# A change to a kernel

A Trainium2 kernel in raw Bass. Each change is traced through the code before it is run; then its result is given, and at the end why.

## The inputs

From the reference program:

~~~python
kernel_name = 'mk_gnn_resnorm_d2_gnn_r8_81a827'
~~~

The reference program's inputs, by name, type and shape:

~~~text
x: float32 [6250, 128]
src: int32 [100000]
dst: int32 [100000]
edge_attr_128: float32 [100000, 128]
edge_type_100: int32 [100000]
L0_gnn_fc_w: float32 [512, 128]
L0_gnn_attn: float32 [100, 4, 128]
L1_gnn_W: float32 [128, 128]
L1_gnn_b: float32 [128]
L1_gnn_a1_w: float32 [128]
L1_gnn_a1_b: float32 [1]
L1_gnn_a2_w: float32 [128]
L1_gnn_a2_b: float32 [1]
~~~

## The kernel

This version passes the check below. Parts that the changes do not touch are left out, as marked.

~~~python
from contextlib import ExitStack
import concourse.bass as bass
from concourse import mybir
ALU = mybir.AluOpType
ACT = mybir.ActivationFunctionType
AX = mybir.AxisListType
F32 = mybir.dt.float32
BF16 = mybir.dt.bfloat16
I32 = mybir.dt.int32
U16 = mybir.dt.uint16
F16 = mybir.dt.float16
P = 128
N = 6250
E = 100000
NP = P * -(-N // P)
BN = 122
BMUL, BSHIFT = 2149, 18
NS = -(-N // BN)
NX = NS * BN
# ... lines 20 to 25 stand in the diff
EP = G0 * GE
T0 = G0 * TG
HALF = T0 // 2
G1 = 8 * -(-(G0 + NS) // 8)
G1_LEAST = 8 * -(-G0 // 8)
T1 = G1 * TG
W = 64
NREL, NH = 100, 4
D4 = NH * P
SLOTS = 4
S1 = 8
LAG = 3
AHEAD = 5
HROW = P + 2
HX = P + 3
OROW = P + 1
BIG = 1.0e30
SLOPE0, SLOPE1, EPS = 0.2, 0.01, 1e-5
J = 32
# ... lines 45 to 47 left out
CH = -(-T1 // P)
TS = CH * P * P
TRASH = 2 * TS
# ... lines 51 to 57 stand in the diff
        def sem(name):
            return ctx.enter_context(nc.semaphore(name))
        def sems(name, n):
            return [sem(f"{name}{i}") for i in range(n)]
        base_dram = nc.dram_tensor("base_dram", (2, G0), I32).ap()
        table = nc.dram_tensor("sorted_edges", (TRASH + NS * J, 1), F32).ap()
        h_dram = nc.dram_tensor("h_rows", (NX, HROW), F32).ap()
        loc_dram = nc.dram_tensor("sorted_sources", (TS // GE, GE), BF16).ap()
        iota_i = sb("iota_i", [P, 2 * P], I32)
        iota_row = sb("iota_row", [P, P])
        iota_ci = sb("iota_ci", [P, 1], I32)
        iota_col = sb("iota_col", [P, 1])
        neg_col = sb("neg_col", [P, 1])
        ident = sb("ident", [P, P])
# ... lines 72 to 77 left out
        eps_col = sb("eps_col", [P, 1])
# ... lines 79 to 81 left out
        wt_sb = sb("wt_sb", [P, HX])
        b_rep = sb("b_rep", [P, HX])
        a_rep = sb("a_rep", [P, 2, P])
        a_col = sb("a_col", [P, 2])
        ab_rep = sb("ab_rep", [P, 2])
# ... lines 87 to 101 left out
        first = sb("first", [NS, 1])
# ... lines 103 to 107 left out
        tot_i = sb("tot_i", [NS, 1], I32)
        n_live = sb("n_live", [P, 1])
        more_groups = sb("more_groups", [P, 1], I32)
# ... lines 111 to 116 stand in the diff
        arena = sb("arena", [P, NS * T0 // 2])
# ... lines 118 to 123 stand in the diff
        accT = sb("accT", [P, max(NP + W, NX)])
        stats = sb("stats", [BN, NS, 6])
        mv = sb("mv", [BN, NS, 2])
# ... lines 127 to 133 stand in the diff
        rel_oh = sb("rel_oh", [NREL, 2, GE], BF16)
        xg = sb("xg", [P, SLOTS, TG, HROW])
        pks = sb("pks", [P, SLOTS, TG], I32)
# ... lines 137 to 153 left out
        dm = sb("dm", [P, 4])
# ... lines 155 to 158 left out
        ss = rank_pay[:, :, :].rearrange("p a k -> p (a k)")[:, 0:CH * P].bitcast(I32)
# ... lines 160 to 165 left out
        tab = w_flat[:, 0:2 * CH * P].rearrange("p (s k) -> p s k", s=2)
        tab_sum = e_sb[:, :, :, :].rearrange("p s u k -> p (s u k)")[:, 0:CH * P]
# ... lines 168 to 177 left out
        loc_i = y_high[:, 0:CH * P].bitcast(I32)
        loc_b = hs[:, :, :].rearrange("p a k -> p (a k)")[:, GE:GE + CH * P // 2].bitcast(BF16)
# ... lines 180 to 187 left out
        ssf = y_high[:, 0:CH * P]
        s1_rest = accT[:, 0:G1]
        both = z_flat[:, 0:CH * P].bitcast(I32)
        msg_flat = msg[:, :, :, :].rearrange("p s u k -> p (s u k)")
        blk_f, live = [msg_flat[:, j * G1:(j + 1) * G1] for j in range(2)]
# ... lines 193 to 195 left out
        before = accT[0:NS, 2 * GE:2 * GE + T0]
# ... lines 197 to 199 left out
        off = e_sb[:, 1, :, :].rearrange("p u k -> p (u k)").bitcast(F16)[:, 0:T0]
# ... lines 201 to 211 stand in the diff
        s_const = sem("s_const")
# ... lines 213 to 227 left out
        n_rs = sem("n_rs")
        fin_act = sem("fin_act")
        fin_dve = sem("fin_dve")
        s_picked = sem("s_picked")
        s_pk = sem("s_pk")
        e_in = sems("e_in", SLOTS)
        rel_in = sems("rel_in", 2)
        xg_in = sems("xg_in", SLOTS)
        sc_in = sems("sc_in", SLOTS)
# ... lines 237 to 242 left out
        r_done = sem("r_done")
# ... lines 244 to 250 stand in the diff
        pk_ready = sem("pk_ready")
# ... lines 252 to 269 left out
        meet_turn = sem("meet_turn")
# ... lines 271 to 282 stand in the diff
        h_out = sem("h_out")
# ... lines 284 to 289 left out
        g_in = sems("g_in", S1)
        i1_ready = sem("i1_ready")
        s1_ready = sem("s1_ready")
        s_loc = sem("s_loc")
        loc_out = sem("loc_out")
# ... lines 295 to 307 left out
        h_scaled = sem("h_scaled")
# ... lines 309 to 314 stand in the diff
            return eng.value_load(passes[0:1, 0:1], min_val=1, max_val=MAX_PASSES)
# ... lines 316 to 318 left out
        def meet(eng, p):
            eng.sem_inc(pass_end, 1)
            eng.wait_ge(pass_go, p + 1)
            eng.sem_inc(meet_turn, 1)
        block = ctx.enter_context(nc.Block())
        @block.sync
        def _(sp):
            sp.dma_start(src_i[:, :], src_pg).then_inc(s_load, 16)
# ... lines 327 to 334 left out
            for j, (col, bias) in enumerate(((a2, a2b), (a1, a1b))):
                sp.dma_start(a_col[:, j:j + 1], col.rearrange("(k o) -> k o", o=1)).then_inc(s_load, 16)
                sp.dma_start(ab_rep[:, j:j + 1],
                             bias.rearrange("(o k) -> o k", o=1).to_broadcast([P, 1])).then_inc(s_load, 16)
# ... lines 339 to 344 left out
            sp.wait_ge(s_fillm, 1)
# ... lines 346 to 351 stand in the diff
                    sp.wait_ge(f_done, 2 * (g - SLOTS + 1))
                sp.dma_start(e_sb[:, k % SLOTS, :, :],
                             e[bass.ds(g * P, P), :].rearrange("p (u k) -> p u k", u=TG)).then_inc(e_in[k % SLOTS], 16)
                if k >= 2 or not lead:
                    sp.wait_ge(rel_absd, g - 1)
                sp.dma_start(rel_sb[:, k % 2, :],
                             rel_g[bass.ds(g, 1), :].to_broadcast([NREL, GE])).then_inc(rel_in[k % 2], 16)
            with sp.Fori(0, pass_count(sp)) as p:
# ... lines 360 to 364 left out
                for k in range(SLOTS):
                    sp.wait_ge(sc_in[k], PASS_SC * (p + 1))
                    sp.sem_inc(sp_turn, 1)
                sp.wait_ge(pass_end, 4)
# ... lines 369 to 417 stand in the diff
            pool.iota(iota_i[:, :], pattern=[[1, 2 * P]], base=0, channel_multiplier=0).then_inc(s_iota, 1)
            pool.iota(iota_ci[:, :], pattern=[[0, 1]], base=0, channel_multiplier=1).then_inc(s_iota, 1)
            pool.wait_ge(s_filled, 16)
            def group(g, k, lead):
# ... lines 422 to 424 left out
                pool.sem_inc(pool_turn, 1)
# ... lines 426 to 437 left out
            with pool.Fori(0, pass_count(pool)) as p:
# ... lines 439 to 448 left out
                for k in range(SLOTS):
# ... lines 450 to 456 stand in the diff
                    pool.wait_ge(o_done, g - S1 + 1)
                pool.sem_inc(pool_turn, 1)
# ... lines 459 to 461 left out
            more = group_count(pool)
# ... lines 463 to 468 left out
        def _(act):
# ... lines 470 to 476 left out
            def relation(g, k, lead):
# ... lines 478 to 480 left out
                nc.scalar.activation(rel_abs[:, :], rel_sb[:, k % 2, :], ACT.Abs,
                                     bias=neg_col[0:NREL, :]).then_inc(rel_absd, 1)
# ... lines 483 to 485 left out
                nc.scalar.activation(rel_oh[:, k % 2, :], rel_abs[:, :], ACT.Relu, bias=1.0,
                                     scale=-1.0).then_inc(rel_ready, 1)
# ... lines 488 to 492 left out
            def blocks(g, k, lead):
                if k >= 2 or not lead:
                    act.wait_ge(r_done, g - 1)
                for u in range(TG):
                    ins = nc.scalar.activation(boh[:, k % 2, u, :],
# ... lines 498 to 517 left out
            with act.Fori(0, pass_count(act)) as p:
# ... lines 519 to 529 left out
                act.wait_ge(rel_ready, G0)
# ... lines 531 to 542 stand in the diff
                    act.wait_ge(g_in[k], 16 * TG + (g - k - S1) * 8)
                nc.scalar.activation(idx1[:, k, :], sd[:, bass.ds(g * TG, TG)], ACT.Copy).then_inc(i1_ready, 1)
            def block_s1(g, k, lead):
                if not lead:
                    act.wait_ge(sm_done, g - S1 + 1)
                nc.scalar.activation(mparts[:, k, 0, :], s1_parts[:, bass.ds(g, 1), :].rearrange("p o c -> p (o c)"),
                                     ACT.Copy).then_inc(s1_ready, 1)
            def penalty(g, k, lead):
# ... lines 551 to 553 left out
                nc.scalar.activation(pen[:, k % 2, :], mT[:, k % 2, :], ACT.Identity, bias=neg_big[:, :],
                                     scale=BIG).then_inc(pen_ready, 1)
            def decays(g, k, lead):
                act.wait_ge(m_ready, g + 1)
                if k >= 4 or not lead:
                    act.wait_ge(st_ready, g - 3)
                nc.scalar.activation(decay[:, k % 4:k % 4 + 1], dm[:, k % 4:k % 4 + 1], ACT.Exp).then_inc(decay_ready, 1)
# ... lines 561 to 565 left out
            def scale(g, k, lead):
                act.wait_ge(pr_ready, g + 1)
# ... lines 568 to 574 stand in the diff
                    probs(g - 1, (k - 1) % S1, lead)
                    scale(g - 1, (k - 1) % S1, lead)
                    decays(g - 1, (k - 1) % S1, lead)
            more = group_count(act)
            tail = act.snap(more + (G1_LEAST - S1))
# ... lines 580 to 594 left out
            for k in range(S1):
                if k < S1 - AHEAD:
                    idx(tail + (k + AHEAD), k + AHEAD, False)
                    block_s1(tail + (k + AHEAD), k + AHEAD, False)
                step1(tail + k, k, False, k == S1 - 1)
# ... lines 600 to 613 stand in the diff
                pe.wait_ge(s_oh, q + 1)
                for hf in range(2):
                    mm = pe.matmul(WP[hf][0:NS, 0:HALF], sel[:, NS - 1 - q:2 * NS - 1 - q],
                                   onehot[:, q, hf * HALF:(hf + 1) * HALF], start=(q == 0), stop=(q == NS - 1))
            mm.then_inc(s_cnt, 1)
            pe.wait_ge(s_pad, 1)
            pe.matmul(EPS_T[0:NS, 0:1], tri[0:NS, 0:NS], pad_f[:, :], start=True, stop=True).then_inc(s_bb, 1)
            pe.wait_ge(s_long, 1)
            pe.matmul(AP_[:, 0:NS], ones[0:NS, :], long_diag[:, :], start=True, stop=True).then_inc(s_longd, 1)
            pe.wait_ge(s_ge, 1)
            pe.wait_ge(s_passes, 1)
            pe.matmul(AP_[:, 0:G1], ones[0:NS, :], ge[:, :], start=True, stop=True).then_inc(s_bb, 1)
            pe.wait_ge(s_tb, 1)
            for q in range(NS):
                if q >= 2:
                    pe.wait_ge(s_picked, q - 1)
                for hf in range(2):
                    pe.matmul(FP[q % 2][:, hf, 0:HALF], tri_b[:, :], onehot[:, q, hf * HALF:(hf + 1) * HALF],
                              start=True, stop=False)
                    mm = pe.matmul(FP[q % 2][:, hf, 0:HALF], ident_b[:, q:q + 1].to_broadcast([P, P]),
                                   off[:, hf * HALF:(hf + 1) * HALF], start=False, stop=True)
# ... lines 635 to 640 stand in the diff
                if u == 0:
# ... lines 642 to 644 left out
                mm = pe.matmul(FP[u // 2][:, u % 2, :], e_sb[:, k, u, :], fc_sb[:, :],
                               start=True, stop=True)
                if u % 2 == 1:
                    mm.then_inc(f_done, 1)
# ... lines 649 to 652 left out
                for j in range(3):
                    mm = pe.matmul(WP[u % 2][:, :], rel_oh[:, k % 2, u * P:(u + 1) * P], at_p[:, j, :],
                                   start=(j == 0), stop=(j == 2))
                mm.then_inc(w_done, 1)
            def aggregate(g, k, lead):
# ... lines 658 to 661 left out
                for u in range(TG):
                    mm = pe.matmul(AP_[:, 0:W], msg[:, k % 2, u, :], doh[:, k % 2, u, :], start=(u == 0),
                                   stop=(u == TG - 1))
                mm.then_inc(agg_done, 1)
            def compact(g, k, lead):
# ... lines 667 to 670 left out
                for u in range(TG):
                    mm = pe.matmul(EPS_T[0:NS, 0:J], boh[:, k % 2, u, :], joh[:, k % 2, u, :],
# ... lines 673 to 682 left out
            with pe.Fori(0, pass_count(pe)) as p:
# ... lines 684 to 689 left out
                aggregate(G0 - 1, SLOTS - 1, False)
# ... lines 691 to 722 stand in the diff
            pe.wait_ge(l1_ready, 1)
            def rows(g, k, lead):
# ... lines 725 to 727 left out
                for u in range(TG):
                    mm = pe.matmul(FP[k % 2][:, 0, u * P:(u + 1) * P], hg[k][:, u, P + 1:P + 2].to_broadcast([P, P]),
                                   ident[:, :], start=True, stop=True)
                mm.then_inc(rows_done, 1)
            def back(g, k, lead):
# ... lines 733 to 736 left out
                for u in range(TG):
                    mm = pe.matmul(EPS_T[:, u * 2 * PARTS3:(u + 1) * 2 * PARTS3], mT[:, k % 2, u * P:(u + 1) * P],
                                   mparts[:, k, :, :].rearrange("p c a -> p (c a)"), start=True, stop=True)
                mm.then_inc(sm_done, 1)
            def attend(g, k, lead):
# ... lines 742 to 745 left out
                for u in range(TG):
                    mm = pe.matmul(AP_[:, 0:P + 1], spots[k % 4][:, u, :], hg[k][:, u, 0:P + 1],
# ... lines 748 to 768 left out
        def _(dve):
            v = nc.vector
            steps = [0]
            def link(ins):
                steps[0] += 1
                ins.then_inc(dve_step, 1)
                dve.wait_ge(dve_step, steps[0])
# ... lines 776 to 788 left out
            link(v.tensor_copy(iota_col[:, :], iota_ci[:, :]))
            v.tensor_scalar(neg_col[:, :], iota_col[:, :], -1.0, None, ALU.mult)
            v.tensor_scalar(trash[:, :], iota_col[0:NS, :], float(J), float(TRASH), ALU.mult, ALU.add)
# ... lines 792 to 800 stand in the diff
            v.tensor_tensor(bas_f[:, 1, :], bas_f[:, 1, :], bas_f[:, 0, :], ALU.subtract).then_inc(s_basef, 1)
            link(v.tensor_scalar(bk_i[:, :], src_i[:, :], BMUL, None, ALU.mult))
            link(v.tensor_scalar(bk_i[:, :], bk_i[:, :], BSHIFT, None, ALU.arith_shift_right))
            link(v.tensor_copy(bk_b[:, :], bk_i[:, :]))
            for q in range(NS):
                v.tensor_scalar(onehot[:, q, :], bk_b[:, :], float(q), None, ALU.is_equal).then_inc(s_oh, 1)
# ... lines 807 to 846 left out
            v.tensor_scalar(shift[:, :], passes[:, :], float(J), float(J), ALU.mult, ALU.subtract).then_inc(s_passes, 1)
            dve.wait_ge(s_passes, 1)
            link(v.scalar_tensor_tensor(first[:, :], first[:, :], shift[0:NS, 0:1], trash[:, :], ALU.add, ALU.subtract))
# ... lines 850 to 855 stand in the diff
            dve.wait_ge(s_bb, 2)
            link(v.tensor_copy(blk_f[:, :], AP_[:, 0:G1]))
            v.tensor_scalar(bg[:, :], blk_f[0:NS, :], iota_col[0:NS, 0:1], None, ALU.is_equal)
# ... lines 859 to 864 stand in the diff
            link(v.tensor_scalar(more_groups[:, :], n_live[:, :], float(S1 - 1), None, ALU.add))
            link(v.tensor_scalar(more_groups[:, :], more_groups[:, :], S1.bit_length() - 1, S1.bit_length() - 1,
                                 ALU.arith_shift_right, ALU.logical_shift_left))
            v.tensor_scalar(more_groups[:, :], more_groups[:, :], G1_LEAST, None, ALU.subtract).then_inc(s_count, 1)
            for q in range(NS):
# ... lines 870 to 872 left out
                v.copy_predicated(pos[q % 2].rearrange("p (a c) -> p a c", a=2),
                                  onehot[:, q, :].bitcast(U16).rearrange("p (a c) -> p a c", a=2),
                                  FP[q % 2][:, :, 0:HALF]).then_inc(s_picked, 1)
            dve.wait_ge(s_picked, NS)
            v.scalar_tensor_tensor(rank[:, :], pos[0], shift[:, 0:1], pos[1], ALU.subtract, ALU.add)
            dve.wait_ge(s_wa, 1)
            v.memset(wt_sb[:, P:P + 1], 0.0)
# ... lines 880 to 890 stand in the diff
                    dve.wait_ge(agg_done, g - 1)
                v.tensor_tensor(doh[:, k % 2, :, :],
                                iota_row[:, 0:W].rearrange("p (o w) -> p o w", o=1).to_broadcast([P, TG, W]),
                                dloc[:, bass.ds(g * TG, TG)].rearrange("p (u o) -> p u o", o=1)
                                .to_broadcast([P, TG, W]), ALU.is_equal).then_inc(doh_ready, 1)
            def records(g, k, lead):
                if not (lead and k < 2):
                    dve.wait_ge(r_done, g - 1)
                v.tensor_tensor(joh[:, k % 2, :, :], iota_row[:, 0:J].rearrange("p (o w) -> p o w", o=1)
                                .to_broadcast([P, TG, J]),
                                rank[:, bass.ds(g * TG, TG)].rearrange("p (u o) -> p u o", o=1)
                                .to_broadcast([P, TG, J]), ALU.is_equal).then_inc(joh_ready, 1)
# ... lines 903 to 954 left out
            with dve.Fori(0, pass_count(dve)) as p:
# ... lines 956 to 966 left out
                v.tensor_scalar(dloc[:, :], dloc[:, :], float(W), None, ALU.subtract).then_inc(win_step, 1)
                v.tensor_scalar(base_rep, base_rep, W, NP, ALU.add, ALU.min).then_inc(win_step, 1)
                dve.wait_ge(joh_ready, G0)
                dve.wait_ge(r_copied, 2 * G0)
                v.tensor_scalar(rank[:, :], rank[:, :], float(J), None, ALU.add).then_inc(win_step, 1)
                v.tensor_scalar(spot[:, :], spot[:, :], float(J), None, ALU.subtract).then_inc(win_step, 1)
                v.tensor_scalar(left[:, :], left[:, :], float(J), None, ALU.add).then_inc(win_step, 1)
                dve.wait_ge(win_step, 7 * p + 5)
                v.scalar_tensor_tensor(spot_m[:, :], left[:, :], 0.0, spot[:, :], ALU.is_gt,
                                       ALU.mult).then_inc(win_step, 1)
                dve.wait_ge(win_step, 7 * p + 6)
# ... lines 978 to 1029 stand in the diff
            v.memset(top[:, :], -BIG)
            link(v.tensor_copy(s1g[:, :], AP_[:, 0:G1]))
# ... lines 1032 to 1091 left out
            def max_rest(g, k, lead):
# ... lines 1093 to 1095 left out
                v.tensor_tensor(rest[:, :], top[:, 1:2], mparts[:, k, 1, 0:1], ALU.subtract)
                v.tensor_tensor(mparts[:, k, 1, 1:2], top[:, 1:2], mparts[:, k, 1, 0:1], ALU.subtract)
                v.tensor_tensor(dm[:, k % 4:k % 4 + 1], top_old[:, 1:2], top[:, 1:2], ALU.subtract).then_inc(max_step, 1)
# ... lines 1099 to 1130 stand in the diff
            more = group_count(dve)
            tail = dve.snap(more + (G1_LEAST - S1))
# ... lines 1133 to 1140 left out
            for j in range(LAG, 1, -1):
                update(tail + (S1 - j), S1 - j, False)
            last = (tail + (S1 - 1), S1 - 1, False)
            edge_parts(*last)
# ... lines 1145 to 1173 stand in the diff
    import concourse.bacc as bacc
# ... lines 1175 to 1181 left out
    rel_p = np.zeros(EP, np.int32)
# ... lines 1183 to 1188 stand in the diff
        "dst_g": dst_p,
        "rel_g": rel_p.reshape(G0, P, TG).transpose(0, 2, 1).reshape(G0, GE),
# ... lines 1191 to 1205 left out
~~~

## The check

Each version is built for the chip and then run in the instruction-level simulator with its race detector on. The run must end, and the outputs must be finite and agree with the reference within bounds. A version can fail by a data race, a semaphore race, a deadlock, NaN or inf, wrong values, a read of memory that it has not written, or a refusal by the build. The simulator fills memory that was never written with NaN and refuses most reads of bytes that still belong to an earlier tile.

## Change 1, to the kernel above

~~~diff
--- before.py
+++ after.py
@@ -20,6 +20,8 @@
 NLAST = N - (NS - 1) * BN
 PARTS = ((0, 112), (112, BN))
 CHUNKS = [(q, min(q + 8, NS)) for q in range(0, NS, 8)]
+HC = 4
+HCHUNKS = NS // HC
 TG = 4
 GE = TG * P
 G0 = 4 * -(-E // (4 * GE))
@@ -51,7 +53,7 @@
 MAX_PASSES = max(-(-NP // W), GE // J)
 PASS_IN = 16 * TG * G0 // SLOTS
 PASS_SC = 16 * G0 // SLOTS
-def build(nc, x, e, src_pg, dst_pg, dst_g, rel_g, fcT, attn, WT, Wn, b, a1, a1b, a2, a2b, out):
+def build(nc, x, x_t, e, src_pg, dst_pg, dst_g, rel_g, fcT, attn, WT, Wn, b, a1, a1b, a2, a2b, out):
     with ExitStack() as ctx:
         def sb(name, shape, dt=F32):
             return ctx.enter_context(nc.sbuf_tensor(name, shape, dt))
@@ -111,6 +113,12 @@
         pad_f = sb("pad_f", [NS, 1])
         end_f = sb("end_f", [NS, 1])
         blk_i = sb("blk_i", [P, G1], I32)
+        prev_i = sb("prev_i", [P, G1], I32)
+        prev_f = sb("prev_f", [P, G1])
+        den = sb("den", [BN, 1])
+        spread6 = sb("spread6", [BN, 6])
+        row_new = sb("row_new", [BN, 2, P])
+        mv_new = sb("mv_new", [BN, 2, 2])
         start_b = sb("start_b", [P, G1])
         bg = sb("bg", [NS, G1])
         s1g = sb("s1g", [P, G1])
@@ -118,6 +126,7 @@
         onehot = arena[:, :].bitcast(BF16).rearrange("p (b t) -> p b t", b=NS)
         h_end, o_end = NS * HX, NS * HX + (NS + 1) * OROW
         h_sb = arena[0:BN, 0:h_end].rearrange("p (b k) -> p b k", b=NS)
+        res = arena[0:BN, 0:NS * P].rearrange("p (b k) -> p b k", b=NS)
         o_all = arena[:, h_end:o_end]
         o_sb = arena[0:BN, h_end:o_end].rearrange("p (b k) -> p b k", b=NS + 1)
         xn = arena[0:BN, o_end:o_end + NS * P].rearrange("p (b k) -> p b k", b=NS)
@@ -127,7 +136,8 @@
         rstd = sb("rstd", [BN, NS])
         nmr = sb("nmr", [BN, NS])
         s1t = sb("s1t", [NS, P])
-        xT = sb("xT", [P, 2, P])
+        cen = sb("cen", [P, P])
+        dot = sb("dot", [P, P])
         e_sb = sb("e_sb", [P, SLOTS, TG, P])
         rel_sb = sb("rel_sb", [NREL, 2, GE], I32)
         rel_abs = sb("rel_abs", [NREL, GE])
@@ -201,11 +211,19 @@
         one_row = xg[0:NS, :, :, :].rearrange("p s u k -> p (s u k)")[:, 0:T0]
         FP = [ctx.enter_context(nc.psum_tensor(f"FP{i}", [P, 2, 512], F32)) for i in range(2)]
         WP = [ctx.enter_context(nc.psum_tensor(f"WP{i}", [P, 512], F32)) for i in range(2)]
+        def turned(q):
+            return FP[q // HC % 2][0:BN, 0, q % HC * P:(q % HC + 1) * P]
+        def h_raw(q):
+            bank = (FP[q // HC % 2][0:BN, 1, :], WP[q // HC % 2][0:BN, :])[q % HC // 2]
+            return bank[:, q % 2 * HX:(q % 2 + 1) * HX]
         EPS_T = ctx.enter_context(nc.psum_tensor("EP", [P, 512], F32))
         AP_ = ctx.enter_context(nc.psum_tensor("AP", [P, 512], F32))
         s_load = sem("s_load")
-        x_in = sems("x_in", len(CHUNKS))
-        x_zero = sem("x_zero")
+        xt_in = sem("xt_in")
+        acc_free = sem("acc_free")
+        acc_zero = sem("acc_zero")
+        s_wcen = sem("s_wcen")
+        s_wcc = sem("s_wcc")
         o_zero = sem("o_zero")
         s_iota = sem("s_iota")
         dve_step = sem("dve_step")
@@ -244,7 +262,7 @@
         r_copied = sem("r_copied")
         t_sum = sem("t_sum")
         t_turned = sem("t_turned")
-        t_read = sem("t_read")
+        act_turn = sem("act_turn")
         pool_turn = sem("pool_turn")
         sp_turn = sem("sp_turn")
         dve_turn = sem("dve_turn")
@@ -271,12 +289,17 @@
         pass_go = sem("pass_go")
         win_step = sem("win_step")
         n_tr = sem("n_tr")
-        n_add = sem("n_add")
+        m_stat = sem("m_stat")
+        m_var = sem("m_var")
+        m_std = sem("m_std")
+        m_inv = sem("m_inv")
+        m_rs = sem("m_rs")
+        t_cast = sem("t_cast")
+        s_ssf = sem("s_ssf")
+        pool_step = sem("pool_step")
         n_var = sem("n_var")
         n_std = sem("n_std")
         n_x1 = sem("n_x1")
-        n_xT = sem("n_xT")
-        n_xTc = sem("n_xTc")
         n_h = sem("n_h")
         n_hb = sem("n_hb")
         s_srt = sem("s_srt")
@@ -309,6 +332,9 @@
         o_done = sem("o_done")
         st_ready = sem("st_ready")
         s_out = sem("s_out")
+        res_step = sem("res_step")
+        res_new = sem("res_new")
+        res_kept = sem("res_kept")
         NLOADS = 14
         def pass_count(eng):
             eng.wait_ge(s_passes, 1)
@@ -346,6 +372,8 @@
             sp.dma_start(table[0:TRASH, :].rearrange("(c p r) k -> p c (r k)", p=P, r=D4),
                          zero.rearrange("p (o r) -> p o r", o=1).to_broadcast([P, TRASH // (P * D4), D4])
                          ).then_inc(s_filled, 16)
+            sp.wait_ge(acc_free, 1)
+            sp.dma_start(accT[:, 0:N], x_t).then_inc(xt_in, 16)
             sp.wait_ge(s_pk, 1)
             def group(g, k, lead):
                 if not lead:
@@ -369,49 +397,42 @@
                 for signal in (*pass_sems, pass_end):
                     sp.sem_clear(signal)
                 sp.sem_inc(pass_go, 1)
-            for c, (q0, q1) in enumerate(CHUNKS):
-                full = min(q1, NS - 1)
-                for a, b1 in PARTS:
-                    sp.dma_start(xn[a:b1, q0:full, :],
-                                 x[q0 * BN:full * BN, :].rearrange("(b p) k -> p b k", p=BN)[a:b1, :, :]
-                                 ).then_inc(x_in[c], 16)
-            sp.wait_ge(x_zero, 1)
-            sp.dma_start(xn[0:NLAST, NS - 1, :], x[(NS - 1) * BN:N, :]).then_inc(x_in[-1], 16)
             for side_of in range(2):
                 sp.dma_start(tab[:, side_of, :].rearrange("p (c r) -> p c r", r=P),
                              table[side_of * TS:(side_of + 1) * TS, :].rearrange("(c p r) k -> p c (r k)", p=P, r=P)
                              ).then_inc(s_srt, 16)
-            sp.wait_ge(s_loc, 1)
-            sp.dma_start(loc_dram.rearrange("g (u r) -> (g u) r", r=P).rearrange("(c p) r -> p c r", p=P),
-                         loc_b.rearrange("p (c r) -> p c r", r=P)).then_inc(loc_out, 16)
-            sp.wait_ge(loc_out, 16)
             def sources(g, k, lead):
                 if not lead:
                     sp.wait_ge(mT_ready, g - RSLOTS + 1)
                 sp.dma_start(loc_row[:, k % RSLOTS, :],
                              loc_dram[bass.ds(g, 1), :].to_broadcast([P, GE])).then_inc(loc_in[k % RSLOTS], 16)
+            for c in range(HCHUNKS):
+                sp.wait_ge(n_hb, HC * (c + 1))
+                for a, b1 in PARTS:
+                    sp.dma_start(h_dram.rearrange("(b p) k -> p b k", p=BN)[a:b1, HC * c:HC * (c + 1), :],
+                                 h_sb[a:b1, HC * c:HC * (c + 1), 0:HROW]).then_inc(h_out, 16)
+                if c == HCHUNKS // 2:
+                    sp.wait_ge(s_loc, 1)
+                    sp.dma_start(loc_dram.rearrange("g (u r) -> (g u) r", r=P).rearrange("(c p) r -> p c r", p=P),
+                                 loc_b.rearrange("p (c r) -> p c r", r=P)).then_inc(loc_out, 16)
+            sp.wait_ge(loc_out, 16)
             for k in range(RSLOTS):
                 sources(k, k, True)
-            for q0, q1 in CHUNKS:
-                sp.wait_ge(n_hb, q1)
-                for a, b1 in PARTS:
-                    sp.dma_start(h_dram.rearrange("(b p) k -> p b k", p=BN)[a:b1, q0:q1, :],
-                                 h_sb[a:b1, q0:q1, 0:HROW]).then_inc(h_out, 16)
             more = group_count(sp)
             for k in range(RSLOTS, S1):
                 sources(k, k, False)
             with sp.Fori(S1, sp.snap(more + (G1_LEAST - S1 + 1)), S1) as i:
                 for k in range(S1):
                     sources(i + k, k, False)
-            sp.wait_ge(h_out, 32 * len(CHUNKS))
+            sp.wait_ge(h_out, 32 * HCHUNKS)
             for q0, q1 in CHUNKS:
                 full = min(q1, NS - 1)
                 sp.wait_ge(fin_act, q1 // 2)
                 sp.wait_ge(fin_dve, q1 // 2)
                 for a, b1 in PARTS:
                     sp.dma_start(out[q0 * BN:full * BN, :].rearrange("(b p) k -> p b k", p=BN)[a:b1, :, :],
-                                 xn[a:b1, q0:full, :]).then_inc(s_out, 16)
-            sp.dma_start(out[(NS - 1) * BN:N, :], xn[0:NLAST, NS - 1, :]).then_inc(s_out, 16)
+                                 res[a:b1, q0:full, :]).then_inc(s_out, 16)
+            sp.dma_start(out[(NS - 1) * BN:N, :], res[0:NLAST, NS - 1, :]).then_inc(s_out, 16)
             sp.wait_ge(s_out, 16 * (2 * len(CHUNKS) + 1))
         @block.gpsimd
         def _(pool):
@@ -450,7 +471,7 @@
                     pool.wait_ge(xg_in[k], PASS_IN * (p + 1))
                 meet(pool, p)
             pool.memset(o_all, 0.0).then_inc(o_zero, 1)
-            pool.wait_ge(h_out, 32 * len(CHUNKS))
+            pool.wait_ge(h_out, 32 * HCHUNKS)
             def group1(g, k, lead):
                 pool.wait_ge(i1_ready, g + 1)
                 if not lead:
@@ -531,12 +552,20 @@
                 act.wait_ge(w_copied, TG * G0)
                 act.wait_ge(r_copied, 2 * G0)
                 meet(act, p)
-            act.wait_ge(n_var, 1)
-            nc.scalar.activation(rstd[:, :], mv[:, :, 1], ACT.Sqrt, bias=eps_col[0:BN, :]).then_inc(n_std, 1)
-            act.wait_ge(n_rs, 1)
-            for q in range(NS):
-                nc.scalar.activation(xn[:, q, :], xn[:, q, :], ACT.Identity, bias=nmr[:, q:q + 1],
-                                     scale=rstd[:, q:q + 1]).then_inc(n_x1, 1)
+            for c in range(HCHUNKS + 1):
+                if c < HCHUNKS:
+                    run = slice(HC * c, HC * (c + 1))
+                    act.wait_ge(m_var, c + 1)
+                    nc.scalar.activation(rstd[:, run], mv[:, run, 1], ACT.Sqrt, bias=eps_col[0:BN, :]).then_inc(m_std, 1)
+                if c:
+                    act.wait_ge(m_rs, c)
+                    for q in range(HC * (c - 1), HC * c):
+                        nc.scalar.activation(xn[:, q, :], turned(q), ACT.Identity, bias=nmr[:, q:q + 1],
+                                             scale=rstd[:, q:q + 1]).then_inc(n_x1, 1)
+                if c == HCHUNKS // 2:
+                    act.wait_ge(t_turned, 1)
+                    nc.scalar.activation(both[:, 0:4 * P], EPS_T[:, :], ACT.Copy)
+                    nc.scalar.activation(both[:, 4 * P:CH * P], AP_[:, 0:(CH - 4) * P], ACT.Copy).then_inc(t_cast, 1)
             act.wait_ge(s_dec, 1)
             def idx(g, k, lead):
                 if not lead:
@@ -568,7 +597,17 @@
                 for u in range(TG):
                     nc.scalar.activation(hg[k][:, u, 0:P + 1], hg[k][:, u, 0:P + 1], ACT.Identity, bias=0.0,
                                          scale=pr[:, k % 2, u:u + 1]).then_inc(h_scaled, 1)
+            def keep(g, s):
+                b = act.value_load(prev_i[0:1, bass.ds(g, 1)], min_val=0, max_val=NS - 1)
+                act.wait_ge(res_new, g + 1)
+                act.sem_inc(act_turn, 1)
+                nc.scalar.activation(res[:, bass.ds(b, 1), :].rearrange("p o k -> p (o k)"), row_new[:, s, :],
+                                     ACT.Copy).then_inc(res_kept, 1)
+                nc.scalar.activation(mv[:, bass.ds(b, 1), :].rearrange("p o k -> p (o k)"), mv_new[:, s, :],
+                                     ACT.Copy).then_inc(res_kept, 1)
             def step1(g, k, lead, last=False):
+                if not (lead and k <= LAG):
+                    keep(g - LAG - 1, (k - LAG - 1) % 2)
                 if not last:
                     penalty(g + 1, (k + 1) % S1, lead and k < S1 - 1)
                 if not (lead and k == 0):
@@ -600,14 +639,14 @@
             probs(tail + (S1 - 1), S1 - 1, False)
             scale(tail + (S1 - 1), S1 - 1, False)
             decays(tail + (S1 - 1), S1 - 1, False)
-            for c, (q0, q1) in enumerate(CHUNKS):
-                run = slice(q0, q1)
-                act.wait_ge(n_var, c + 2)
-                nc.scalar.activation(rstd[:, run], mv[:, run, 1], ACT.Sqrt, bias=eps_col[0:BN, :]).then_inc(n_std, 1)
-                act.wait_ge(n_rs, c + 2)
-                for q in range(q0, q1, 2):
-                    nc.scalar.activation(xn[:, q, :], xn[:, q, :], ACT.Identity, bias=nmr[:, q:q + 1],
-                                         scale=rstd[:, q:q + 1]).then_inc(fin_act, 1)
+            for j in range(LAG + 1, 0, -1):
+                keep(tail + (S1 - j), (S1 - j) % 2)
+            act.wait_ge(n_var, 1)
+            nc.scalar.activation(rstd[:, :], mv[:, :, 1], ACT.Sqrt, bias=eps_col[0:BN, :]).then_inc(n_std, 1)
+            act.wait_ge(n_rs, 1)
+            for q in range(0, NS, 2):
+                nc.scalar.activation(res[:, q, :], res[:, q, :], ACT.Identity, bias=nmr[:, q:q + 1],
+                                     scale=rstd[:, q:q + 1]).then_inc(fin_act, 1)
         @block.tensor
         def _(pe):
             for q in range(NS):
@@ -635,6 +674,8 @@
                 mm.then_inc(s_rank, 1)
             pe.matmul(WP[0][:, 0:2], w_out[:, :], a_col[:, :], start=True, stop=True).then_inc(s_wa, 1)
             pe.wait_ge(s_wac, 1)
+            pe.matmul(WP[1][:, 0:HX], cen[:, :], wt_sb[:, :], start=True, stop=True).then_inc(s_wcen, 1)
+            pe.wait_ge(s_wcc, 1)
             pe.wait_ge(s_const, 2)
             def products(g, k, lead, u):
                 pair = 2 * g + u // 2
@@ -691,32 +732,26 @@
                 pe.wait_ge(agg_done, G0)
                 pe.wait_ge(acc_done, G0)
                 meet(pe, p)
-            for q in range(NS):
-                if q >= 4:
-                    pe.wait_ge(n_add, q - 3)
-                pe.transpose(FP[q // 2 % 2][0:BN, q % 2, 0:P], accT[:, q * BN:(q + 1) * BN],
-                             ident[:, :]).then_inc(n_tr, 1)
-            pe.wait_ge(t_sum, 1)
-            for c in range(CH):
-                mm = pe.transpose((EPS_T, AP_)[c // 4][:, c % 4 * P:(c % 4 + 1) * P], tab_sum[:, c * P:(c + 1) * P],
-                                  ident[:, :])
-            mm.then_inc(t_turned, 1)
-            pe.wait_ge(n_add, NS)
-            for q in range(NS + 1):
-                if q < NS:
-                    pe.wait_ge(n_x1, q + 1)
-                    if q >= 2:
-                        pe.wait_ge(n_xTc, q - 1)
-                    pe.transpose(WP[q % 2][:, 0:BN], xn[:, q, :], ident[0:BN, 0:BN]).then_inc(n_xT, 1)
-                if q:
-                    j = q - 1
-                    pe.wait_ge(n_xTc, j + 1)
-                    if j >= 4:
-                        pe.wait_ge(n_hb, j - 3)
-                    pe.matmul(FP[j // 2 % 2][0:BN, j % 2, 0:HX], xT[:, j % 2, 0:BN], wt_sb[:, :], start=True,
-                              stop=True).then_inc(n_h, 1)
+            for c in range(HCHUNKS):
+                blocks = range(HC * c, HC * (c + 1))
+                if c >= 2:
+                    pe.wait_ge(n_x1, HC * (c - 1))
+                for q in blocks:
+                    mm = pe.transpose(turned(q), accT[:, q * BN:(q + 1) * BN], ident[:, :])
+                mm.then_inc(n_tr, 1)
+                if c >= 2:
+                    pe.wait_ge(n_hb, HC * (c - 1))
+                for q in blocks:
+                    mm = pe.matmul(h_raw(q), accT[:, q * BN:(q + 1) * BN], wt_sb[:, :], start=True, stop=True)
+                mm.then_inc(n_h, 1)
+                if c == HCHUNKS // 2 - 2:
+                    pe.wait_ge(t_sum, 1)
+                    for u in range(CH):
+                        mm = pe.transpose((EPS_T, AP_)[u // 4][:, u % 4 * P:(u % 4 + 1) * P],
+                                          tab_sum[:, u * P:(u + 1) * P], ident[:, :])
+                    mm.then_inc(t_turned, 1)
             pe.wait_ge(n_hb, NS)
-            pe.wait_ge(t_read, 1)
+            pe.wait_ge(t_cast, 1)
             pe.transpose(EPS_T[0:NS, 0:BN], h_sb[:, :, HX - 1], ident[0:BN, 0:BN]).then_inc(n_s1t, 1)
             pe.wait_ge(n_s1c, 1)
             pe.matmul(AP_[:, 0:G1], s1t[:, :], bg[:, :], start=True, stop=True).then_inc(n_s1g, 1)
@@ -792,9 +827,11 @@
             link(v.tensor_scalar(blk_odd[:, :], iota_ci[0:NS, :], 1, None, ALU.bitwise_and))
             v.tensor_scalar(side[:, :], blk_odd[:, :], float(TS), None, ALU.mult)
             v.tensor_scalar(ident[:, :], iota_row[:, :], iota_col[:, 0:1], None, ALU.is_equal)
+            v.tensor_scalar(cen[:, :], iota_row[:, :], iota_col[:, 0:1], None, ALU.is_equal)
             v.tensor_scalar(ident_b[:, :], iota_row[:, :], iota_col[:, 0:1], None, ALU.is_equal)
             v.tensor_scalar(tri[:, :], iota_row[:, :], iota_col[:, 0:1], None, ALU.is_gt)
             link(v.tensor_scalar(tri_b[:, :], iota_row[:, :], iota_col[:, 0:1], None, ALU.is_gt))
+            v.tensor_scalar(cen[:, :], cen[:, :], 1.0 / P, None, ALU.subtract)
             dve.wait_ge(s_load, 16 * NLOADS)
             v.tensor_reduce(bas_f[:, 1, :], dst_win[:, :, :], AX.X, ALU.max)
             link(v.tensor_reduce(bas_f[:, 0, :], dst_win[:, :, :], AX.X, ALU.min))
@@ -850,6 +887,8 @@
             v.tensor_scalar(spot[:, :], before_v[:, :, 0], first[:, 0:1], None, ALU.add)
             link(v.tensor_scalar(left[:, :], left[:, :], shift[0:NS, 0:1], None, ALU.subtract))
             link(v.scalar_tensor_tensor(spot_m[:, :], left[:, :], 0.0, spot[:, :], ALU.is_gt, ALU.mult))
+            dve.sem_inc(acc_free, 1)
+            v.memset(accT[:, N:], 0.0).then_inc(acc_zero, 1)
             v.tensor_scalar(spot_i[:, :], spot_m[:, :], trash[:, 0:1], None, ALU.add)
             link(v.tensor_scalar(ge[:, :], iota_i[0:NS, 0:G1], float(GE), None, ALU.mult))
             v.tensor_scalar(ge[:, :], ge[:, :], end_f[:, 0:1], None, ALU.is_ge).then_inc(s_ge, 1)
@@ -859,6 +898,8 @@
             link(v.memset(start_b[:, 0:1], 1.0))
             link(v.tensor_tensor(start_b[:, 1:G1], blk_f[:, 1:G1], blk_f[:, 0:G1 - 1], ALU.not_equal))
             v.tensor_scalar(start_b[:, :], start_b[:, :], -2.0 * BIG, BIG, ALU.mult, ALU.add)
+            link(v.tensor_scalar(prev_f[:, :], blk_f[:, :], 1.0, 0.0, ALU.subtract, ALU.max))
+            v.tensor_scalar(prev_i[:, :], prev_f[:, :], float(NS - 1), None, ALU.min)
             v.tensor_scalar(blk_i[:, :], blk_f[:, :], float(OROW), None, ALU.mult).then_inc(s_blk, 1)
             link(v.tensor_scalar(live[:, :], blk_f[:, :], float(NS), None, ALU.is_lt))
             link(v.tensor_reduce(n_live[:, :], live[:, :], AX.X, ALU.add))
@@ -880,11 +921,15 @@
             v.memset(b_rep[:, P:P + 1], 1.0)
             v.tensor_copy(wt_sb[:, P + 1:HX], WP[0][:, 0:2]).then_inc(s_wac, 1)
             for j in range(2):
-                link(v.tensor_tensor_reduce(xT[:, 0, :], b_rep[:, 0:P], a_rep[:, j, :], 1.0, 0.0, ALU.mult, ALU.add,
+                link(v.tensor_tensor_reduce(dot[:, :], b_rep[:, 0:P], a_rep[:, j, :], 1.0, 0.0, ALU.mult, ALU.add,
                                             dm[:, j:j + 1]))
-            v.tensor_tensor(b_rep[:, P + 1:HX], dm[:, 0:2], ab_rep[:, :], ALU.add)
+            link(v.tensor_tensor(b_rep[:, P + 1:HX], dm[:, 0:2], ab_rep[:, :], ALU.add))
+            dve.wait_ge(s_wcen, 1)
+            link(v.tensor_copy(wt_sb[:, :], WP[1][:, 0:HX]))
+            dve.sem_inc(s_wcc, 1)
             dve.wait_ge(s_filled, 16)
-            link(v.memset(accT[:, :], 0.0))
+            dve.wait_ge(acc_zero, 1)
+            dve.wait_ge(xt_in, 16)
             dve.sem_inc(s_pk, 1)
             def window(g, k, lead):
                 if k >= 2 or not lead:
@@ -978,52 +1023,42 @@
                 v.tensor_scalar(spot_i[:, :], spot_m[:, :], trash[:, 0:1], None, ALU.add).then_inc(win_step, 1)
                 dve.wait_ge(win_step, 7 * p + 7)
                 meet(dve, p)
-            v.memset(xn[:, NS - 1, :], 0.0).then_inc(x_zero, 1)
-            def moments(first, end):
-                for q in range(first, end):
-                    ins = v.bn_stats(stats[:, q, :], xn[:, q, :])
-                link(ins)
-                for q in range(first, end):
-                    ins = v.bn_aggr(mv[:, q, :], stats[:, q, :])
-                ins.then_inc(n_var, 1)
-            def rates(n, run):
-                dve.wait_ge(n_std, n)
-                link(v.reciprocal(rstd[:, run], rstd[:, run]))
-                v.scalar_tensor_tensor(nmr[:, run], mv[:, run, 0], -1.0, rstd[:, run], ALU.mult,
-                                       ALU.mult).then_inc(n_rs, 1)
-            for c, (q0, q1) in enumerate(CHUNKS):
-                dve.wait_ge(x_in[c], 48 if q1 == NS else 32)
-                for q in range(q0, q1):
-                    dve.wait_ge(n_tr, q + 1)
-                    v.tensor_tensor(xn[:, q, :], xn[:, q, :], FP[q // 2 % 2][0:BN, q % 2, 0:P],
-                                    ALU.add).then_inc(n_add, 1)
-            dve.wait_ge(s_srt, 32)
-            v.tensor_tensor(tab_sum, tab[:, 0, :], tab[:, 1, :], ALU.add).then_inc(t_sum, 1)
-            dve.wait_ge(n_add, NS)
-            moments(0, NS)
-            rates(1, slice(0, NS))
-            dve.wait_ge(t_sum, 1)
-            link(v.tensor_copy(loc_i, tab_sum))
-            link(v.tensor_scalar(loc_i, loc_i, 255, P - 1, ALU.bitwise_and, ALU.bitwise_xor))
-            v.tensor_copy(loc_b, loc_i).then_inc(s_loc, 1)
-            for q in range(NS + 1):
-                if q < NS:
-                    dve.wait_ge(n_xT, q + 1)
-                    if q >= 2:
-                        dve.wait_ge(n_h, q - 1)
-                    v.tensor_copy(xT[:, q % 2, 0:BN], WP[q % 2][:, 0:BN]).then_inc(n_xTc, 1)
-                if q:
-                    j = q - 1
-                    dve.wait_ge(n_h, j + 1)
-                    v.tensor_tensor(h_sb[:, j, :], FP[j // 2 % 2][0:BN, j % 2, 0:HX], b_rep[0:BN, :],
-                                    ALU.add).then_inc(n_hb, 1)
-            dve.wait_ge(t_turned, 1)
-            v.tensor_copy(both[:, 0:4 * P], EPS_T[:, :])
-            v.tensor_copy(both[:, 4 * P:CH * P], AP_[:, 0:(CH - 4) * P]).then_inc(t_read, 1)
-            dve.wait_ge(t_read, 1)
+            for c in range(HCHUNKS + 1):
+                new, old = range(HC * c, HC * (c + 1)), range(HC * (c - 1), HC * c)
+                run = slice(HC * (c - 1), HC * c)
+                if c < HCHUNKS:
+                    dve.wait_ge(n_tr, c + 1)
+                    for q in new:
+                        ins = v.bn_stats(stats[:, q, :], turned(q))
+                    ins.then_inc(m_stat, 1)
+                if c:
+                    dve.wait_ge(m_std, c)
+                    v.reciprocal(rstd[:, run], rstd[:, run]).then_inc(m_inv, 1)
+                if c < HCHUNKS:
+                    dve.wait_ge(m_stat, c + 1)
+                    for q in new:
+                        ins = v.bn_aggr(mv[:, q, :], stats[:, q, :])
+                    ins.then_inc(m_var, 1)
+                if c:
+                    dve.wait_ge(m_inv, c)
+                    v.scalar_tensor_tensor(nmr[:, run], mv[:, run, 0], -1.0, rstd[:, run], ALU.mult,
+                                           ALU.mult).then_inc(m_rs, 1)
+                    dve.wait_ge(n_h, c)
+                    for q in old:
+                        v.scalar_tensor_tensor(h_sb[:, q, :], h_raw(q), rstd[:, q:q + 1], b_rep[0:BN, :], ALU.mult,
+                                               ALU.add).then_inc(n_hb, 1)
+                if c == HCHUNKS // 2 - 2:
+                    dve.wait_ge(s_srt, 32)
+                    v.tensor_tensor(tab_sum, tab[:, 0, :], tab[:, 1, :], ALU.add).then_inc(t_sum, 1)
+                    dve.wait_ge(t_sum, 1)
+                    link(v.tensor_copy(loc_i, tab_sum))
+                    link(v.tensor_scalar(loc_i, loc_i, 255, P - 1, ALU.bitwise_and, ALU.bitwise_xor))
+                    v.tensor_copy(loc_b, loc_i).then_inc(s_loc, 1)
+            dve.wait_ge(t_cast, 1)
             v.tensor_scalar(sd, both, 8, None, ALU.arith_shift_right).then_inc(s_dec, 1)
             link(v.tensor_scalar(ss, both, 255, P - 1, ALU.bitwise_and, ALU.bitwise_xor))
-            v.tensor_copy(ssf, ss)
+            dve.wait_ge(s_loc, 1)
+            v.tensor_copy(ssf, ss).then_inc(s_ssf, 1)
             dve.wait_ge(n_s1t, 1)
             v.tensor_copy(s1t[:, 0:BN], EPS_T[0:NS, 0:BN]).then_inc(n_s1c, 1)
             dve.wait_ge(n_s1g, 1)
@@ -1099,32 +1134,75 @@
             def max_out(g, k, lead):
                 dve.wait_ge(max_step, 4 * g + 4)
                 v.tensor_tensor(mparts[:, k, 1, 2:3], rest[:, :], mparts[:, k, 1, 1:2], ALU.subtract).then_inc(m_ready, 1)
+            dve.wait_ge(s_ssf, 1)
             def spread(g, k, lead):
                 if k >= 4 or not lead:
                     dve.wait_ge(o_done, g - 3)
                 v.tensor_tensor(spots[k % 4], iota_row[:, :].rearrange("p (o w) -> p o w", o=1).to_broadcast([P, TG, P]),
                                 ssf[:, bass.ds(g * TG, TG)].rearrange("p (u o) -> p u o", o=1)
                                 .to_broadcast([P, TG, P]), ALU.is_equal).then_inc(spots_ready, 1)
+            def res_floor(g):
+                b = dve.value_load(prev_i[0:1, bass.ds(g, 1)], min_val=0, max_val=NS - 1)
+                dve.wait_ge(st_ready, g + 1)
+                v.tensor_scalar(den[:, :], o_sb[:, bass.ds(b, 1), P:P + 1].rearrange("p o k -> p (o k)"), 1.0e-30, None,
+                                ALU.max).then_inc(res_step, 1)
+                return b
+            def res_inverse(g):
+                dve.wait_ge(res_step, 4 * g + 1)
+                v.reciprocal(den[:, :], den[:, :]).then_inc(res_step, 1)
+            def res_sum(g, b, s, lead):
+                dve.wait_ge(res_step, 4 * g + 2)
+                if not lead:
+                    dve.wait_ge(res_kept, 2 * (g - 1))
+                v.scalar_tensor_tensor(row_new[:, s, :],
+                                       o_sb[:, bass.ds(b, 1), 0:P].rearrange("p o k -> p (o k)"), den[:, 0:1],
+                                       xn[:, bass.ds(b, 1), :].rearrange("p o k -> p (o k)"), ALU.mult,
+                                       ALU.add).then_inc(res_step, 1)
+            def res_stats(g, s):
+                dve.wait_ge(res_step, 4 * g + 3)
+                dve.sem_inc(dve_turn, 1)
+                v.bn_stats(spread6[:, :], row_new[:, s, :]).then_inc(res_step, 1)
+            def res_moments(g, s):
+                dve.wait_ge(res_step, 4 * g + 4)
+                dve.sem_inc(dve_turn, 1)
+                v.bn_aggr(mv_new[:, s, :], spread6[:, :]).then_inc(res_new, 1)
+            def result(g, s):
+                b = res_floor(g)
+                res_inverse(g)
+                res_sum(g, b, s, False)
+                res_stats(g, s)
+                res_moments(g, s)
             def step1(g, k, lead, last=False):
                 prev = None if lead and k == 0 else (g - 1, (k - 1) % S1, lead)
-                if not (lead and k < LAG):
+                done = None if lead and k < LAG else g - LAG
+                if done is not None:
                     update(g - LAG, (k - LAG) % S1, lead)
                 max_old(g, k, lead)
                 maximum(g, k, lead)
+                if done is not None:
+                    b = res_floor(done)
                 if prev:
                     edge_parts(*prev)
                 max_raw(g, k, lead)
+                if done is not None:
+                    res_inverse(done)
                 if prev:
                     edge_sum(*prev)
                 max_lrelu(g, k, lead)
+                if done is not None:
+                    res_sum(done, b, (k - LAG) % 2, lead and k < LAG + 2)
                 if prev:
                     edge_lrelu(*prev)
                 max_rest(g, k, lead)
                 if prev:
                     edge_shift(*prev)
+                if done is not None:
+                    res_stats(done, (k - LAG) % 2)
                 max_out(g, k, lead)
                 if not last:
                     members(g + 1, (k + 1) % S1, lead and k < S1 - 1)
+                if done is not None:
+                    res_moments(done, (k - LAG) % 2)
                 spread(g, k, lead)
             dve.wait_ge(o_zero, 1)
             dve.wait_ge(s_blk, 1)
@@ -1145,29 +1223,25 @@
             edge_sum(*last)
             edge_lrelu(*last)
             edge_shift(*last)
+            for j in range(LAG, 1, -1):
+                result(tail + (S1 - j), (S1 - j) % 2)
             update(*last)
-            def average(q0, q1):
-                run = slice(q0, q1)
-                link(v.tensor_scalar(rstd[:, run], o_sb[:, run, P], 1.0e-30, None, ALU.max))
-                link(v.reciprocal(rstd[:, run], rstd[:, run]))
-                for q in range(q0, q1):
-                    ins = v.scalar_tensor_tensor(xn[:, q, :], o_sb[:, q, 0:P], rstd[:, q:q + 1], xn[:, q, :],
-                                                 ALU.mult, ALU.add)
-                link(ins)
-                moments(q0, q1)
-            def normalise(c):
-                q0, q1 = CHUNKS[c]
-                rates(c + 2, slice(q0, q1))
-                dve.wait_ge(n_rs, c + 2)
-                for q in range(q0 + 1, q1, 2):
-                    v.tensor_scalar(xn[:, q, :], xn[:, q, :], rstd[:, q:q + 1], nmr[:, q:q + 1], ALU.mult,
-                                    ALU.add).then_inc(fin_dve, 1)
+            result(tail + (S1 - 1), (S1 - 1) % 2)
             dve.wait_ge(st_ready, dve.snap(more + G1_LEAST))
-            average(*CHUNKS[0])
-            for c in range(1, len(CHUNKS)):
-                average(*CHUNKS[c])
-                normalise(c - 1)
-            normalise(len(CHUNKS) - 1)
+            dve.wait_ge(res_kept, dve.snap(2 * (more + G1_LEAST)))
+            link(v.tensor_scalar(den[:, :], o_sb[:, NS - 1, P:P + 1], 1.0e-30, None, ALU.max))
+            link(v.reciprocal(den[:, :], den[:, :]))
+            link(v.scalar_tensor_tensor(res[:, NS - 1, :], o_sb[:, NS - 1, 0:P], den[:, 0:1], xn[:, NS - 1, :],
+                                        ALU.mult, ALU.add))
+            link(v.bn_stats(spread6[:, :], res[:, NS - 1, :]))
+            v.bn_aggr(mv[:, NS - 1, :], spread6[:, :]).then_inc(n_var, 1)
+            dve.wait_ge(n_std, 1)
+            link(v.reciprocal(rstd[:, :], rstd[:, :]))
+            v.scalar_tensor_tensor(nmr[:, :], mv[:, :, 0], -1.0, rstd[:, :], ALU.mult, ALU.mult).then_inc(n_rs, 1)
+            dve.wait_ge(n_rs, 1)
+            for q in range(1, NS, 2):
+                v.tensor_scalar(res[:, q, :], res[:, q, :], rstd[:, q:q + 1], nmr[:, q:q + 1], ALU.mult,
+                                ALU.add).then_inc(fin_dve, 1)
 def kernel(x, src, dst, edge_attr_128, edge_type_100, L0_gnn_fc_w, L0_gnn_attn, L1_gnn_W, L1_gnn_b, L1_gnn_a1_w,
            L1_gnn_a1_b, L1_gnn_a2_w, L1_gnn_a2_b):
     import numpy as np
@@ -1183,6 +1257,7 @@
     rel_p[:E] = edge_type_100
     arrays = {
         "x": np.asarray(x),
+        "x_t": np.asarray(x).T,
         "e": e.reshape(G0, P, TG, P).transpose(0, 3, 2, 1).reshape(G0 * P, GE),
         "src_pg": src_p.reshape(G0, P, TG).transpose(1, 0, 2).reshape(P, T0),
         "dst_pg": dst_p.reshape(G0, P, TG).transpose(1, 0, 2).reshape(P, T0),
~~~

### Trace

1. Hunks in order.
 - HC=4 and HCHUNKS=NS//HC are added, and `build` takes `x_t`.
 - New SBUF: `prev_i`, `prev_f`, `den`, `spread6`, `row_new`, `mv_new`, `cen`, `dot`. `xT` goes. `res` is a view of the arena over `h_sb`.
 - PSUM: `turned` (FP half 0) and `h_raw` (FP half 1 and WP).
 - Semaphores change, a net gain of about five.
 - Sync: x is loaded transposed into `accT`, h is stored in 13 chunks, the `loc_out` store moves, and outputs leave from `res`.
 - Scalar: a chunked sqrt/normalise, casts into `both`, and `keep`.
 - Tensor: a centring matmul; transposes and h products per chunk.
 - Vector: `cen`, the `acc_free`/`acc_zero` hand-over, `prev_i`, the chunk loop, the `res_*` pipeline and a new finish.
 - Host: `x_t` is added.

2. Sizes. NS=ceil(6250/122)=52, HCHUNKS=13, NX=6344, NP=6272, so `accT` has 6344 columns. G0=196, T0=784, G1=248, CH=8, G1_LEAST=200, HX=131. The arena has 52*392=20384 columns; h_end=6812, o_end=13649, and xn ends at 20305. `res` takes 6656 columns, inside `h_sb`. SBUF growth is about 3 KB per partition; the total cannot be formed.

3. Does the early x load overwrite a live view of `accT`? `before` is columns 1024..1807, read through `before_v` for `spot`. `dve.sem_inc(acc_free, 1)` follows two links, which wait for later Vector instructions. The load covers 0:6250, the memset 6250:6344, so they are disjoint. `dve.wait_ge(acc_zero, 1)` and `dve.wait_ge(xt_in, 16)` stand before `s_pk`, and sync queues the load before its own `s_pk` wait. Some views, such as those at lines 193-199 and `pos`, are left out and cannot be checked.

4. Is the centring right? `cen` is the identity minus 1/128, with `link(tri_b)` between its two writes. PE waits `s_wac`, writes WP[1]; Vector waits `s_wcen`, copies into `wt_sb`, raises `s_wcc`; PE waits for it. `cen` is symmetric, so z times cen·W equals (z−mean)·W, scaled later by rstd. The ones column gives 0 plus `b_rep`=1. The values agree with normalise-then-multiply.

5. PSUM by bank. `turned` uses 4*128=512 columns, one bank. `h_raw` puts two 131-column blocks in each bank, 262 columns. For c=2, PE waits n_x1>=4, chunk 0's normalisations on Scalar, which follow m_rs 1 and therefore chunk 0's bn_stats. Then n_hb>=4 frees FP half 1 and WP. At c=12 the waits are 44 and 44, chunk 10. Scalar reads chunk c−1 in one FP tensor, Vector's bn_stats reads chunk c in the other. Each fp32 product is a single start/stop matmul, so clearing neighbours' bits loses nothing, as the Trainium skill's PSUM page explains: data is not cleared.

6. Could the chunk loop stall? Vector c=0 raises m_var 1; Scalar c=0 raises m_std 1; Vector c=1 makes m_inv 1, m_var 2, m_rs 1; Scalar c=1 normalises. At c=4 PE posts n_tr 5 and n_h 5 before waiting `t_sum`; Vector c=4 needs n_tr 5, m_std 4, n_h 4, all available. Scalar c=6 waits `t_turned` after posting n_x1=24, which PE c=7 needs. Vector c=13 waits m_std 13 and n_h 13. No cycle.

7. Aliases after sorting. `ssf` and `loc_i` share `y_high`; the wait on `s_loc` before `ssf` closes that. Scalar writes `both`, and both Vector and PE wait `t_cast` before reading it or reusing EPS_T. The conversion to int32 of integral fp32 sums is the same value the Vector copy made.

8. Does PE reach FP in the next phase while Scalar still reads chunk 12? PE waits n_hb 52, not n_x1 52. `rows` reads `hg`, filled by a gather behind `i1_ready`, which Scalar raises after its chunk loop. The Trainium skill gives ScalarE a strict FIFO. The wait lines 725-727 are omitted, but rows of `hg` cannot be read before `g_in`; the gather orders it.

9. `res` over `h_sb`: does `keep` write while h rows are still stored? Pool waits h_out>=32*13=416, the exact total of two stores per chunk, before any gather. `keep(0)` needs res_new 1, which needs st_ready 1 and therefore gathered rows. The column transpose of `h_sb` ended at n_s1t, which Vector awaited. Ordered.

10. Slots and counts. Vector at step g finishes group g−3; res_step goes 4g+1..4g+4, each stage waiting on its predecessor. `res_sum` for group 2 waits res_kept>=2, group 0 kept; slot 0 is free. At group 100 it waits 198, groups 0..98. Scalar at step 4 keeps group 0, slot 0; parities match because tails are multiples of 8. The end keeps tail+4..tail+7; Vector's results for tail+5, +6, then +7 complete the set.

11. Could `keep` deadlock? At Scalar step g it waits for res_new g−3, raised in Vector step g−1. That step needs scaled group g−4, from Scalar step g−3, the penalty for g−1 issued at step g−2, and res_kept through group g−6, posted at step g−2. All lie earlier. The last res_kept target, 2*(more+200), equals two per group.

12. Which block does each result take? blk−1, clamped to 0..51. While group g is in block 0 the provisional row for block 0 is written and later overwritten; with den floored at 1e-30 it stays finite. The first group of block b+1 finalises b. Block 51 is computed directly after all keeps. 100000 edges over 52 blocks make an empty block unlikely; the drawing is not printed.

13. `prev_i` is ready before its loads: Vector waits `s_blk`, Scalar follows through m_var. xn for block 51 is written before `idx`, hence before the first `res_sum`. The last sqrt reads mv after n_var, which follows res_kept. fin_act and fin_dve each reach 26=52//2.

14. Weighing. The riskiest new access is `accT[:, 0:N]` loaded early, closed by `acc_free` after the linked `spot_m`, subject to omitted views; next is `res` over `h_sb`, closed by the h_out 416 wait. No printed line yields a fault, so the forecast is a pass.

Verdict before the run: it passes the check (chance of passing: 74 in 100).

### Result

The version failed with a data race.

~~~text
RaceCondition: Single-core race (core 0)
WRITE(arena) without proper synchronization with prior op WRITE(arena) which is Activation instruction #4896, but this WRITE is only synchronized with Activation instructions through #4890.
Prior Instruction I-2912 : ACT Activation out=[dt.float32@arena_set:R[Activation_tmp_2910][[20384, 122], [1, 128]]] in=[dt.float32@row_new_set:[[256, 122], [1, 128]], 0, 1, 0] func=ActivationFunctionType.Copy  update:S[res_kept]++1
[cut]
~~~

## Trying a fix

The message names an Activation copy from `row_new` into `arena` (I-2912, #4896): the first copy of `keep`, which the change added. The later write is cut off; it knows Activation only through #4890. Groups of one block share `prev_i`, so successive `keep` calls write the same rows of `res` and `mv`. `keep(g)` waits for `res_new` g+1, but `res_sum(g)` waited only for `res_kept` 2(g-1), which counts groups 0..g-2. Nothing there orders it behind `keep(g-1)`. Inside `step1` the `pr_ready` wait in `scale` comes in between; the closing loop of four `keep` calls has none, so the clash is likely there. `keep(g)` must wait until `res_kept` reaches 2g. Placed inside `keep`, one wait covers every call and both copies, without relying on left-out lines.

~~~diff
--- before.py
+++ after.py
@@ -600,4 +600,5 @@
             def keep(g, s):
                 b = act.value_load(prev_i[0:1, bass.ds(g, 1)], min_val=0, max_val=NS - 1)
+                act.wait_ge(res_kept, 2 * g)
                 act.wait_ge(res_new, g + 1)
                 act.sem_inc(act_turn, 1)
~~~

Each `keep` raises `res_kept` twice, so 2g means that groups 0..g-1 have landed in `res` and `mv`. The awaited increments come earlier on Scalar, so no cycle arises; for group 0 the target is 0. The increments that the wait does not count follow it in the same queue. No space is added. The remaining risk is that the cut message meant another writer, or that the final normalisation hides a second fault; a pass is likelier. Chance of passing: 80 in 100.

The patched version passed the check.

The run confirms that the wait on `res_kept` at 2g removes the reported race and that no second fault stops the patched version, which was not run on a chip. It does not show which `keep` calls clashed, nor whether `step1` needed the wait. The patch cures the fault: successive writes now complete in order. It rules out any overlap between one group's `mv` copy and the next group's `res` copy.

## Why change 1 failed

The deciding rule, borne out by the message and the passing run, is that queue order on the Scalar engine does not count as completion: a second write of the same bytes needs a wait or an explicit drain from which the completion of the first follows. Before the change, `average` wrote each block's row once, at a fixed index, and `link` and `n_rs` ordered the later rewrite. Harm on a chip is unclear: the Trainium skill's PSUM page calls the ScalarE queue strict FIFO, while its page on ScalarE activation LUTs says that back-to-back ACTIVATEs overlap.

The trace in hindsight. Step 10 stopped short at "At group 100 it waits 198, groups 0..98". The number is right and leaves group 99 uncovered, yet it was used only to free a `row_new` slot. Setting the destination of `keep` beside 198 would have shown the gap.

Step 12 said that the provisional row is "later overwritten" and assumed that order. Its sentence that the first group of block b+1 finalises b holds for the value, but leaves out that every later group of that block writes the row again.

Step 14 was wrong that no printed line yields a fault, and its list of the riskiest accesses left out the repeated write in `keep`. Step 13 argued that Vector waits `s_blk` and Scalar follows through `m_var`; the printed `s_blk` wait stands after the chunk loop that raises `m_var`, so it does not carry that chain. The `link` calls after the `prev_i` write are the better support.

Step 8 used the FIFO to place Scalar's reads before a later signal; that argument does not replace a completion wait between Scalar writes.

To carry over. When a change adds a per-group write at a runtime index that may repeat, check that write against the previous group's write of the same destination, on the same engine too. A wait that frees a two-slot source buffer reaches only two groups back and does not order it.
